# A change to a kernel

A Trainium2 kernel in raw Bass. Each change is traced through the code before it is run; then its result is given, and at the end why.

## The inputs

From the reference program:

~~~python
kernel_name = 'mk_adaln_ffn_d1_seqx_r4_e95f4a'
_drawn_inputs = setup_inputs
def setup_inputs(seed: int=0):
    np.random.seed(seed)
    _w = jnp.asarray
    def _rec_inputs():
        import jax
        import jax.numpy as jnp
        _rk = jax.random.key(seed)
        x = -7.109e-05 + 0.9999 * jax.random.normal(jax.random.fold_in(_rk, 1), (64, 64, 1024), jnp.float32)
        _lenS = 64 - jax.random.randint(jax.random.fold_in(_rk, 7), (64,), 0, max(1, 64 // 4) + 1, jnp.int32)
        _lenS2 = 64 - jax.random.randint(jax.random.fold_in(_rk, 8), (64,), 0, max(1, 64 // 4) + 1, jnp.int32)
        itok_B_0_15 = jax.random.randint(jax.random.fold_in(_rk, 11), (64,), 0, 16, jnp.int32)
        return (x, itok_B_0_15)
    x, itok_B_0_15 = _rec_inputs()
    def _L0_cond_setup():
        import jax, jax.numpy as jnp
        import numpy as np
        B, C, T = (64, 64, 1024)
        S, D = (16, 64)
        key = jax.random.key(seed)
        k1, k2, k3 = jax.random.split(key, 3)
        x = jax.random.normal(k1, (B, C, T), dtype=jnp.float32)
        condition = jax.random.randint(k2, (B,), 0, S, dtype=jnp.int64)
        bound = float(np.sqrt(6.0 / C))
        weights = jax.random.uniform(k3, (S, C, D), dtype=jnp.float32, minval=-bound, maxval=bound)
        return {'x': x, 'condition': condition, 'weights': weights}
    _L0_cond_all = _L0_cond_setup()
    _L0_cond_in = {k: v for k, v in _L0_cond_all.items() if k in ('weights',)}
    del _L0_cond_all
    def _L0_ffn_setup():
        import jax, jax.numpy as jnp
        import numpy as np
        BATCH, SEQ, D = (2, 512, 1024)
        K, TOPK, RANK = (64, 16, 16)
        ALPHA = 32.0
        SCALING = ALPHA / RANK
        key = jax.random.key(seed)
        k1, k2, k3, k4 = jax.random.split(key, 4)
        x = jax.random.normal(k1, (BATCH, SEQ, D), dtype=jnp.float32)
        A = jax.random.normal(k2, (K, RANK, D), dtype=jnp.float32) * 0.02
        B = jax.random.normal(k3, (K, D, RANK), dtype=jnp.float32) * 0.02
        Wr = jax.random.normal(k4, (K, D), dtype=jnp.float32) * 0.02
        return {'x': x, 'A': A, 'B': B, 'Wr': Wr}
    _L0_ffn_all = _L0_ffn_setup()
    _L0_ffn_in = {k: v for k, v in _L0_ffn_all.items() if k in ('A', 'B', 'Wr')}
    del _L0_ffn_all
    return {'x': x, 'itok_B_0_15': itok_B_0_15, 'L0_cond_weights': _L0_cond_in['weights'], 'L0_ffn_A': _L0_ffn_in['A'], 'L0_ffn_B': _L0_ffn_in['B'], 'L0_ffn_Wr': _L0_ffn_in['Wr']}
def setup_inputs(seed=0):
    import zlib
    import numpy as np
    out = dict(_drawn_inputs(seed))
    spreads = {}
    factors = {}
    for name, (base, spread) in spreads.items():
        noise = np.random.default_rng([zlib.crc32(name.encode()), seed]).standard_normal(out[name].shape)
        drawn = base * np.exp(spread * noise) if base else spread * noise
        out[name] = jnp.asarray(drawn.astype(out[name].dtype))
    for name, factor in factors.items():
        out[name] = (out[name] * factor).astype(out[name].dtype)
    return out
~~~

## The kernel

This version passes the check below. Parts that the changes do not touch are left out, as marked.

~~~python
from collections import deque
from contextlib import ExitStack
import concourse.bass as bass
from concourse import mybir
F32 = mybir.dt.float32
F32R = mybir.dt.float32r
I32 = mybir.dt.int32
ALU = mybir.AluOpType
AXIS = mybir.AxisListType
ACT = mybir.ActivationFunctionType
NS = 4
# ... lines 12 to 21 stand in the diff
USES2 = ["G12", "G11", "S2", "S3", "G22", "S1", "S4"]
CHAIN = {"P5", "P3", "P7", "P4", "Q6", "Q7", "Q4", "Q3"}
INTO = {"Q2": (4, 0), "Q1": (4, 0), "Q6": (4, 1), "Q7": (0, 1), "Q4": (0, 0), "Q5": (0, 1), "Q3": (4, 1)}
# ... lines 25 to 32 stand in the diff
         4: ((4, 1), (5, 1)), 5: ((6, 1), (7, 1))}
COND0_ORDER = [t for step in range(6) for t in COND0[step]]
# ... lines 35 to 41 stand in the diff
    if m == 1:
        return [("T1", c) for c in LATE[j]]
# ... lines 44 to 49 left out
        return [("T3", c) for c in (((0, 1), (2, 3), (), ()) if s == 0 else EARLY)[j]]
    if m == 5:
# ... lines 52 to 63 stand in the diff
    at, before, holder, nth = {}, {}, {}, {}
    def take(name, s, c):
        k = spare.popleft()
        at[name, s, c], before[name, s, c], holder[k] = k, holder.get(k), (name, s, c)
        nth[name, s, c] = len(nth) + 1
    def give(name, s):
        spare.extend(at[name, s, c] for c in range(4))
    for c in range(4):
        take("y21", 0, c)
    for s in range(NS):
# ... lines 74 to 85 left out
        for m in range(7):
# ... lines 87 to 94 stand in the diff
            spare.extend(range(NO, NO + 4))
    last = {k: [key for key, place in at.items() if place == k and key[1] == 0][-1] for k in (NO + 4, NO + 5)}
    return at, before, nth, last
AT, BEFORE, NTH, LAST_XO = places()
def tile_done(s, m, j):
# ... lines 100 to 124 stand in the diff
    return 5 + COND0_ORDER.index((i, a))
def rows_all(s, r, a):
    return 4 if (s, r, a) == (0, 0, 1) else rows_number(s, 4 * r + 3, a)
# ... lines 128 to 134 stand in the diff
        def sb(name, shape, dt):
# ... lines 136 to 138 left out
        def sem(name):
            return ctx.enter_context(nc.semaphore(name))
        R = sb("R", [128, 2, 8, 512], F32)
        Cq = sb("Cq", [128, 4, 4, 512], F32)
        Op = sb("Op", [128, NO, 2, 512], F32R)
        Wt = sb("Wt", [128, NW, 2, 512], F32R)
        Q = sb("Q", [128, 8, 1024], F32)
        u = sb("u", [128, 4, 512], F32)
        with nc.sbuf_tensor("BR", [128, 3, 4, 512], F32) as BR:
# ... lines 148 to 150 left out
        with nc.sbuf_tensor("xc", [128, 2, 1024], F32) as xc:
# ... lines 152 to 167 left out
        Pb = pb("Pb", [128, 4, 512])
# ... lines 169 to 171 left out
        p_first, p_second, p_cond, p_two = sem("p_first"), sem("p_second"), sem("p_cond"), sem("p_two")
# ... lines 173 to 175 left out
        a_s, a_sc, a_exp, a_sg, a_wr = sem("a_s"), sem("a_sc"), sem("a_exp"), sem("a_sg"), sem("a_wr")
        v_lo = {name: sem(f"v_lo_{name}") for name in [*USES1, "y12", *USES2]}
        v_wlo = sem("v_wlo")
        v_prod = {name: sem(f"v_{name}") for name in ("P1", "P6", "P7", "P4")}
        v_t1, v_t2, v_t3, v_t4 = sem("v_t1"), sem("v_t2"), sem("v_t3"), sem("v_t4")
        v_asum = sem("v_asum")
# ... lines 182 to 189 stand in the diff
        l_x0 = [[sem(f"l_x0{i}{a}") for a in range(2)] for i in range(8)]
        l_x1 = [sem(f"l_x1{n}") for n in range(4)]
        l_an = [[sem(f"l_an{i}{t}") for t in range(2)] for i in range(8)]
        l_b = [sem(f"l_b{i}") for i in range(4)]
        l_xc = [sem(f"l_xc{i}") for i in range(2)]
        l_w = [sem(f"l_w{i}") for i in range(8)]
        l_q = [sem(f"l_q{i}") for i in range(8)]
        o_q = [sem(f"o_q{i}") for i in range(8)]
# ... lines 198 to 204 stand in the diff
        Wa = xc[:, 0, :].rearrange("p (v d) -> p v d", d=64)
# ... lines 206 to 209 left out
        def s2_place(s, c):
# ... lines 211 to 238 stand in the diff
            return y(k, c, c + 1)[:, 0, :]
        def unit_source(n):
            m, j = n // 4, n % 4
            if m < 7:
                return (Q[:, j, 512:1024], Q[:, j, 0:512], Cq[:, 2, j, :], Q[:, j, 512:1024], Q[:, j, 0:512],
                        Q[:, j + 4, 0:512], Q[:, j + 4, 512:1024])[m]
            return (u[:, j, :], BR[:, 0, j, :], BR[:, 0, j, :], BR[:, 1, j, :], u[:, j, :], BR[:, 0, j, :],
                    BR[:, 2, j, :])[m - 7]
        def w_landed(n):
# ... lines 248 to 255 stand in the diff
            if name == "y12":
# ... lines 257 to 274 stand in the diff
        def x0_load(e, i, a):
# ... lines 276 to 285 left out
        def _(e):
            which_regs = [e.alloc_register(f"w{b}") for b in range(8)]
            loaded = [UNITS]
            def weights_load(used):
                while loaded[0] < BASE[NS] and loaded[0] - NW < used:
                    n = loaded[0]
                    k, had = n % NW, n - NW
# ... lines 293 to 308 stand in the diff
                for b in range(8):
                    i, h = 4 * half + b // 2, b % 2
                    e.wait_ge(p_cond, rows_number(s - 1, i, 0 if s > 1 or i < 4 else 1))
# ... lines 312 to 314 left out
            def x_load(s, i):
                k, n = i % 2, 8 * s + i
                if i >= 2:
                    e.wait_ge(p_cond, rows_number(s, i - 2, 0))
# ... lines 319 to 325 stand in the diff
            def q_load(s, i):
                n = 8 * s + i
                e.dma_start(Q[:, i, :], xf[128 * n:128 * n + 128, :]).then_inc(l_q[i], 16)
# ... lines 329 to 354 left out
            for s in range(NS):
                more = s + 1 < NS
                for m in range(7):
# ... lines 358 to 367 stand in the diff
                            e.dma_start(raws[q].rearrange("p a b -> p (a b)"),
                                        B[(1, 1, 0, 0)[q], (0, 1, 1, 0)[q]]).then_inc(l_b[q], 16)
                        if s and 8 <= step < 16:
                            if step < 12:
                                e.wait_ge(o_q[step - 8], 16 * s)
# ... lines 373 to 386 left out
                        if more and step in (24, 26):
                            x_load(s + 1, (step - 24) // 2)
                        if s == 0:
                            unit_store(4 + step)
# ... lines 391 to 404 stand in the diff
                                row = 128 * (8 * s + 4 + 2 * n)
                                e.dma_start(of[row:row + 256, lo:hi].rearrange("(i p) n -> p i n", p=128),
                                            Q[:, 4 + 2 * n:6 + 2 * n, lo:hi]).then_inc(o_two[n], 16)
                        elif name in ("Q1", "Q5", "Q3"):
                            e.wait_ge(v_out, out_done(s, m, i))
# ... lines 410 to 419 left out
        def _(e):
# ... lines 421 to 460 left out
            def second(s, m, i):
# ... lines 462 to 471 stand in the diff
                            e.wait_ge(v_wlo, n + 1)
                    for a, z in ((0, 0), (0, 1), (1, 0)):
                        t = e.matmul(Pb[:, i, :], part((USES2[m], s, c), a)[:, 128 * i:128 * i + 128], Wt[:, k, z, :],
                                     start=fresh and (c, a, z) == (0, 0, 0), stop=(c, a) == (3, 1),
# ... lines 476 to 496 stand in the diff
                t.then_inc(p_two, 1)
            def score(name, s, a, begin):
                for c in range(4):
                    e.wait_ge(v_lo[name], 4 * s + c + 1)
# ... lines 501 to 517 left out
            for s in range(NS):
                more = s + 1 < NS
# ... lines 520 to 561 left out
                                cond_half(0, x0[i], i, a)
# ... lines 563 to 574 stand in the diff
                                cond_half(s + 1, xc[:, k % 2, :], k, a)
        @block.scalar
        def _(e):
            def place_free(key):
                if BEFORE[key]:
                    e.wait_ge(*operand_used(*BEFORE[key]))
                elif AT[key] == NO + 4:
                    e.wait_ge(v_wbd, 16)
                elif NO <= AT[key] < NO + 4:
# ... lines 584 to 598 stand in the diff
                    e.wait_ge(o_t[n % NW], 16 * (n // NW))
                e.copy(Wt[:, n % NW, 0, :], unit_source(n)).then_inc(a_whi, 1)
            def cond_copy(s, i, a):
                v = rows_number(s, i, a)
                e.wait_ge(p_cond, v)
# ... lines 604 to 628 left out
            def hi_second(name, s, c):
# ... lines 630 to 632 left out
                elif name == "G11":
                    e.wait_ge(v_gate[3], 4 * s + c + 1)
                elif name == "S2":
# ... lines 636 to 651 stand in the diff
            x1_load(e, 3)
            e.dma_start(Q[64:128, 0, 512:1024], A[0, 64:128, 512:1024]).then_inc(l_an[0][1], 16)
# ... lines 654 to 682 left out
            for s in range(NS):
                more = s + 1 < NS
                for m, name in enumerate(FIRST):
                    for j in range(4):
                        if s == 0:
# ... lines 688 to 693 left out
                                e.wait_ge(l_b[3], 16)
# ... lines 695 to 702 stand in the diff
                            if h:
# ... lines 704 to 719 left out
                        if (m, j) in ((2, 3), (4, 3) if s else (5, 0)):
                            h = 2 * s + (m > 3)
                            e.wait_ge(p_gturn, h + 1)
                            if s:
                                e.wait_ge(v_gate[3 if h % 2 else 0], 4 * s)
                            elif h == 0:
                                e.wait_ge(v_wr, 1)
                            e.copy(SG[:, h % 2, :], T[:, :, :].rearrange("p a n -> p (a n)")).then_inc(a_sg, 1)
                        if name in a_prod and (s == 0 or j % 2):
# ... lines 729 to 735 stand in the diff
                            e.copy(Cq[:, {"P2": 1, "P1": 0, "P5": 3, "P3": 2}[name], j + 1 - n:j + 1, :],
                                   Pb[:, j + 1 - n:j + 1, :]).then_inc(a_prod[name], n)
# ... lines 738 to 740 left out
                for m in range(7):
                    for i in range(steps(s, m)):
                        step = 4 * m + i
                        if s == 0 and m < 6:
# ... lines 745 to 753 left out
                                e.wait_ge(v_bsum["T1b"], i + 1)
# ... lines 755 to 764 stand in the diff
        def _(e):
            def add(to, one, two, on, op=ALU.add, n=1):
                e.tensor_tensor(to, one, two, op).then_inc(on, n)
# ... lines 768 to 803 stand in the diff
            def sum_t1(s):
                e.wait_ge(v_lo["y11"], 4 * s + 4)
# ... lines 806 to 817 left out
            def sums_a(j):
                A11, A12, A21, S1 = Q[:, j, 0:512], Q[:, j, 512:], Q[:, j + 4, 0:512], Cq[:, 2, j, :]
# ... lines 820 to 841 left out
            def sum_s2(s, c):
                e.wait_ge(v_gate[0], 4 * s + c + 1)
                e.wait_ge(v_gate[3], 4 * s + c + 1)
# ... lines 845 to 851 stand in the diff
                which = [e.snap(r, min_val=0, max_val=15) for r in first_regs]
                for b in range(8):
                    i, h = 4 * half + b // 2, b % 2
# ... lines 855 to 897 left out
            def drain_first(s, m, j):
# ... lines 899 to 901 left out
                name, P = FIRST[m], Pb[:, j + 1 - n:j + 1, :]
                if name == "P1":
                    e.wait_ge(a_prod["P1"], 4 * s + j + 1)
                    e.wait_ge(a_prod["P2"], 4 * s + j + 1)
                    to = Cq[:, 1, j + 1 - n:j + 1, :]
                    add(to, P, to, v_prod["P1"], n=n)
                elif name in v_prod:
# ... lines 909 to 911 left out
                    to = Cq[:, q, j + 1 - n:j + 1, :]
                    add(to, P, to, v_prod[name], n=n)
            def drain_second(s, m, i):
# ... lines 915 to 917 left out
                tile, half = INTO[name][0] + i, INTO[name][1]
                to, P = Q[:, tile - 1:tile + 1, 512 * half:512 * half + 512], Pb[:, i - 1:i + 1, :]
                e.wait_ge(p_second, tile_done2(s, m, i))
                e.wait_ge(l_q[tile - 1], 16 * (s + 1))
                e.wait_ge(l_q[tile], 16 * (s + 1))
# ... lines 923 to 937 stand in the diff
            for c in range(4):
                lo("y21", 0, c)
# ... lines 940 to 947 left out
            for s in range(NS):
                for m in range(7):
                    for j in range(4):
# ... lines 951 to 955 left out
                        if m != 4:
# ... lines 957 to 964 stand in the diff
                            else:
# ... lines 966 to 1004 left out
                        if (s, m, j) == (0, 0, 3):
# ... lines 1006 to 1020 stand in the diff
                                add(u[:, c, :], u[:, c, :], BR[:, 0, c, :], v_bsum["T4b"], ALU.subtract)
                            if step in (3, 4, 5, 6):
                                n = step - 3
                                e.wait_ge(v_wlo, 33 + n)
# ... lines 1025 to 1031 left out
                        if m == 0:
# ... lines 1033 to 1035 left out
                            e.wait_ge(v_gate[1], 4 * s + c + 1)
                            add(q[0], q[0], q[1], v_s1)
                            if c == 3:
                                e.wait_ge(v_s1, 4 * s + 1)
                                sum_s2(s, 0)
# ... lines 1041 to 1048 stand in the diff
                                    sum_s2(s, c + 1)
# ... lines 1050 to 1056 stand in the diff
                        elif s + 1 < NS:
                            lo("y21", s + 1, c)
                        drain_second(s, m, c)
def kernel(x, itok_B_0_15, L0_cond_weights, L0_ffn_A, L0_ffn_B, L0_ffn_Wr):
# ... lines 1061 to 1072 left out
    for name, a in given.items():
        a = np.ascontiguousarray(a)
        arrays[f"in_{name}"] = a
        args.append(nc.dram_tensor(f"in_{name}", a.shape, mybir.dt.from_np(a.dtype), kind="ExternalInput").ap())
    args.append(nc.dram_tensor("out_0", (64, 64, 1024), F32, kind="ExternalOutput").ap())
# ... lines 1078 to 1080 left out
~~~

## The check

Each version is built for the chip and then run in the instruction-level simulator with its race detector on. The run must end, and the outputs must be finite and agree with the reference within bounds. A version can fail by a data race, a semaphore race, a deadlock, NaN or inf, wrong values, a read of memory that it has not written, or a refusal by the build. The simulator fills memory that was never written with NaN and refuses most reads of bytes that still belong to an earlier tile.

## Change 1, to the kernel above

~~~diff
--- before.py
+++ after.py
@@ -12,10 +12,15 @@
 NW = 9
 NO = 8
 UNITS = 56
-BASE = [0, 56, 115, 174, 233]
 WARM = 11
 SPREAD = [1, 3, 4, 7, 16, 18, 20, 22]
 SENT = -3.4028234663852886e38
+TWO = [(), (4, 6), (4, 6), (4, 6)]
+LEVEL = (4, 6)
+USED = [[*range(28)] + [n for m in range(7) for n in (
+    range(56 + 7 * LEVEL.index(m), 63 + 7 * LEVEL.index(m)) if m in TWO[s] else range(28 + 4 * m, 32 + 4 * m))]
+    for s in range(NS)]
+BASE = [sum(len(u) for u in USED[:s]) for s in range(NS + 1)]
 FIRST = ["P2", "P1", "P5", "P3", "P6", "P7", "P4"]
 SECOND = ["Q2", "Q1", "Q6", "Q7", "Q4", "Q5", "Q3"]
 USES1 = ["y21", "y11", "T1", "y22", "T2", "T3", "T4"]
@@ -25,8 +30,9 @@
 FORMS = ["b11", "b21", "t2", "t1", "t3", "b22", "t4"]
 BANK2 = [1, 0, 1, 2, 1, 2, 1]
 INTO2 = [(0, 0), (0, 0), (0, 1), (1, 1), (1, 1), (0, 1), (1, 0)]
+SUMS2 = ["t1", "t2", "t3", "t4"]
 MADE = [0, 6, 1, 4, 2, 3, 5]
-MADE_AT = [0, 2, 4, 6, 12, 13, 15]
+MADE_AT = {4: [20, 21, 22, 23, 24, 25, 26], 6: [0, 2, 4, 6, 12, 13, 15]}
 HEAD = [(0, 0, 0), (0, 0, 1), (1, 0, 0), (1, 0, 1), (2, 0, 0), (0, 1, 0), (1, 1, 0), (2, 0, 1), (3, 0, 0), (2, 1, 0),
         (3, 1, 0), (3, 0, 1)]
 COND0 = {0: ((0, 0), (1, 0)), 1: ((2, 0), (3, 0)), 2: ((4, 0), (5, 0)), 3: ((6, 0), (7, 0)),
@@ -35,7 +41,14 @@
 EARLY, LATE = ((0, 1), (2,), (3,), ()), ((), (0,), (1,), (2, 3))
 NONE = ((), (), (), ())
 def steps(s, m):
-    return 7 if s and m == 6 else 4
+    return 7 if m in TWO[s] else 4
+def cond_step(s, m, i):
+    step = 4 * m + i
+    if s + 1 == NS or i > 3:
+        return None
+    if s == 0:
+        return SPREAD.index(step) if step in SPREAD else None
+    return step // 3 if step in range(2, 24, 3) else None
 def splits_first(s, m, j):
     if m == 0:
         return [("y11", c) for c in (((), (), (0, 1), (2, 3)) if s == 0 else EARLY)[j]]
@@ -52,12 +65,16 @@
         return [("T4", c) for c in EARLY[j]]
     return [("G12", j)]
 def splits_second(s, m, c):
-    if m < 5 or m == 5 and s == 0:
+    if m == 3 and 4 in TWO[s]:
+        return [("G22", k) for k in ((0, 1), (2,), (3,), (4,))[c]]
+    if m == 4 and 4 in TWO[s]:
+        return [("G22", c + 5)] if c < 2 else [("S1", c - 2)] if c < 6 else []
+    if m == 5 and 6 in TWO[s]:
+        return [("S4", k) for k in ((0,), (1, 2), (3,), (4,))[c]]
+    if m == 6 and 6 in TWO[s]:
+        return [("S4", c + 5)] if c < 2 else [("y21", c - 2)] if c < 6 and s + 1 < NS else []
+    if m < 6:
         return [(USES2[m + 1], c)]
-    if m == 5:
-        return [("S4", k) for k in ((0,), (1, 2), (3,), (4,))[c]]
-    if s:
-        return [("S4", c + 5)] if c < 2 else [("y21", c - 2)] if c < 6 and s + 1 < NS else []
     return [("y21", c)] if s + 1 < NS else []
 def places():
     spare = deque([*range(NO), NO + 4, NO + 5])
@@ -87,8 +104,8 @@
             for i in range(steps(s, m)):
                 for name, c in splits_second(s, m, i):
                     take(name, s + (name == "y21"), c)
-                if s and m == 6:
-                    spare.append(at["S4", s, i])
+                if m in TWO[s]:
+                    spare.append(at[USES2[m], s, i])
                 elif i == 3:
                     give(USES2[m], s)
         if s == 0:
@@ -100,25 +117,34 @@
     return 49 * s + 7 * m + (j + 1 if j < 3 else 7)
 def chunk_done(s, m, c):
     return 49 * s + 7 * m + 4 + c
+def chunk_done2(s, m, c):
+    return 7 * sum(k not in TWO[r] for r in range(s + 1) for k in range(7 if r < s else m)) + 4 + c
 def tile_done2(s, m, i):
-    return tile_done(s, m, i) - 7 * max(s - 1, 0)
-def chunk_done2(s, m, c):
-    return chunk_done(s, m, c) - 7 * max(s - 1, 0)
-def form_done(s, k):
-    return 7 * (s - 1) + k + 1
+    return chunk_done2(s, m, 0) - 4 + (i + 1 if i < 3 else 7)
+def form_done(s, m, k):
+    return 7 * level_before(s, m) + k + 1
+def level_before(s, m):
+    return sum(len(TWO[r]) for r in range(s)) + TWO[s].index(m)
 def split_done(name, s, c):
-    return 4 * s + c + 1 if name != "S4" or s == 0 else 7 * s - 3 + c + 1
+    m = USES2.index(name) if name in USES2 else 0
+    return sum(steps(r, m) for r in range(s)) + c + 1
+def outs():
+    order = []
+    for s in range(NS):
+        for m in range(7):
+            if m in TWO[s]:
+                order += [(s, m, 0, 0), (s, m - 1, 3, 1), *((s, m, i, 0) for i in range(1, 7))]
+            elif m + 1 in TWO[s]:
+                order += [(s, m, i, r) for i, r in ((0, 0), (1, 0), (0, 1), (1, 1), (2, 0), (3, 0), (2, 1))]
+            else:
+                order += [(s, m, i, 0) for i in range(4)]
+    return {key: n + 1 for n, key in enumerate(order)}
+OUTS = outs()
 def out_done(s, m, i, r=0):
-    if s == 0:
-        return 4 * m + i + 1
-    base = 28 + 35 * (s - 1)
-    return base + (28 + i if m == 6 else 20 + 2 * i - i % 2 + 2 * r if m == 5 else 4 * m + i) + 1
+    return OUTS[s, m, i, r]
 def unit_use(n):
     s = max(s for s in range(NS) if BASE[s] <= n)
-    return s, n - BASE[s]
-def unit_kept(n):
-    s, i = unit_use(n)
-    return i + 4 if s and i >= 52 else i
+    return s, USED[s][n - BASE[s]]
 def rows_number(s, i, a):
     if s:
         return 16 * s + 2 * i + 2 - a
@@ -128,7 +154,7 @@
 def f(t):
     return t.bitcast(F32)
 def adaln_ffn(nc, x, cond, wts, A, B, Wr, ident, out):
-    Wd = nc.dram_tensor("Wd", (UNITS + 7, 128, 1024), F32, kind="Internal").ap()
+    Wd = nc.dram_tensor("Wd", (UNITS + 14, 128, 1024), F32, kind="Internal").ap()
     xf = x.rearrange("b c t -> (b c) t")
     of = out.rearrange("b c t -> (b c) t")
     with ExitStack() as ctx:
@@ -182,8 +208,8 @@
         v_bsum = {name: sem(f"v_{name}") for name in ("T1b", "T2b", "T3b", "T4b")}
         v_gate = [sem(f"v_gate{q}") for q in range(4)]
         v_s1, v_s2, v_s3, v_s4 = sem("v_s1"), sem("v_s2"), sem("v_s3"), sem("v_s4")
-        v_two, v_twow, v_twolo = sem("v_two"), sem("v_twow"), sem("v_twolo")
-        a_twohi = sem("a_twohi")
+        v_two = sem("v_two")
+        v_wsum, v_made, a_made = sem("v_wsum"), sem("v_made"), sem("a_made")
         v_out, v_top, v_wbd, v_wr = sem("v_out"), sem("v_top"), sem("v_wbd"), sem("v_wr")
         g_zero = sem("g_zero")
         l_cn, l_id, l_wr = sem("l_cn"), sem("l_id"), sem("l_wr")
@@ -198,7 +224,7 @@
         l_t = [sem(f"l_t{i}") for i in range(NW)]
         o_t = [sem(f"o_t{i}") for i in range(NW)]
         o_two = [sem("o_two0"), sem("o_two1")]
-        o_form = [sem("o_form0"), sem("o_form1")]
+        o_made = [sem("o_made0"), sem("o_made1")]
         block = ctx.enter_context(nc.Block())
         raws = [BR[:, 0], BR[:, 1], BR[:, 2], u]
         x0 = [raws[i // 2][:, 2 * (i % 2):2 * (i % 2) + 2, :].rearrange("p a b -> p (a b)") for i in range(8)]
@@ -211,28 +237,37 @@
             return u[:, c, :] if s else R[:, 1, 4 + c, :]
         def part(key, a):
             k = AT[key]
-            if key[0] == "S4" and key[1]:
+            if key[0] in USES2 and USES2.index(key[0]) in TWO[key[1]]:
                 return (Op[:, k, a, :] if k < NO else Ox[:, k - NO, a, :]).rearrange("p (c n) -> p c n", n=256)
             return Op[:, k, a, :] if k < NO else Ox[:, k - NO, a, :] if k < NO + 4 else Xo[:, k - NO - 4, a, :]
         def quarter(block, name):
             c, n = {"b11": (0, 0), "b12": (0, 1), "b21": (1, 0), "b22": (1, 1), "t1": (0, 1), "t2": (0, 0),
                     "t3": (1, 1), "t4": (1, 0)}[name]
             return block[:, 2 * c:2 * c + 2, 256 * n:256 * n + 256]
-        def weight2(k):
+        def weight2(m, k):
             c, n = [(0, 0), (1, 0), (1, 1), (0, 0), (0, 1), (1, 0), (1, 1)][k]
-            return raws[2][:, 2 * c:2 * c + 2, 256 * n:256 * n + 256]
-        def made(k, a):
-            return xc[:, MADE.index(k) % 2, 512 * a:512 * a + 512].rearrange("p (c n) -> p c n", n=256)
-        def out2(r):
-            t, n = INTO2[r]
-            return Q[:, 4 + 2 * n:6 + 2 * n, 512 + 256 * t:768 + 256 * t]
+            return (u if m == 4 else raws[2])[:, 2 * c:2 * c + 2, 256 * n:256 * n + 256]
+        def made(m, n):
+            return raws[1][:, 2 * (n % 2):2 * (n % 2) + 2, :].rearrange("p a n -> p (a n)") if m == 4 else xc[:, n % 2, :]
+        def made_before(m):
+            return 7 * LEVEL.index(m)
+        def stored(m, n):
+            return o_made[n % 2], 16 * (n // 2 + 1) + (64, 48)[n % 2] * LEVEL.index(m)
+        def made_part(m, n, a):
+            return made(m, n)[:, 512 * a:512 * a + 512].rearrange("p (c n) -> p c n", n=256)
+        def out2(m, r):
+            (tile, half), (t, n) = INTO[SECOND[m]], INTO2[r]
+            at = 512 * half + 256 * t
+            return Q[:, tile + 2 * n:tile + 2 * n + 2, at:at + 256]
+        def places2(m):
+            return (Cq[:, 1, :, :], Cq[:, 3, :, :]) if m == 4 else (Cq[:, 2, :, :], u[:, :, :])
         def source(name, s, c):
             if s == 0 and name == "y21":
                 return banks[c]
             if name == "S2":
                 return s2_place(s, c)
-            if name == "S4" and s:
-                return quarter(Cq[:, 2 if FORMS[c][0] == "b" else 3, :, :], FORMS[c])
+            if name in USES2 and USES2.index(name) in TWO[s]:
+                return quarter(places2(USES2.index(name))[FORMS[c][0] == "t"], FORMS[c])
             if name in ("G12", "G22", "G11", "S1", "S3", "S4"):
                 return Cq[:, {"G12": 2, "G22": 1, "G11": 3, "S1": 0, "S3": 3, "S4": 2}[name], c, :]
             k = {"y11": 0, "T1": 0, "T2": 0, "y21": 1, "T4": 1, "y12": 2, "T3": 2, "y22": 3}[name]
@@ -248,8 +283,8 @@
             return 16 * len([i for i in range(UNITS, n + 1) if i % NW == n % NW])
         def w_used(n):
             s, i = unit_use(n)
-            if s and i >= 52:
-                return p_two, form_done(s, i - 52)
+            if i >= UNITS:
+                return p_two, form_done(s, LEVEL[(i - UNITS) // 7], (i - UNITS) % 7)
             m, j = i // 4, i % 4
             return (p_first, tile_done(s, m, j)) if m < 7 else (p_second, chunk_done2(s, m - 7, j))
         def operand_used(name, s, c):
@@ -257,18 +292,18 @@
                 return p_score, 7 * s + 4 + c
             if name in USES1:
                 return p_first, chunk_done(s, USES1.index(name), c)
-            if name == "S4" and s:
-                return p_two, form_done(s, c)
+            if USES2.index(name) in TWO[s]:
+                return p_two, form_done(s, USES2.index(name), c)
             return p_second, chunk_done2(s, USES2.index(name), c)
         def bank_read(s, m, j, second):
             if second and m or not second and not m:
                 s, m, second = (s, m - 1, True) if second else (s - 1, 6, True)
             else:
                 m, second = (6, False) if second else (m - 1, False)
-            if second and m == 6 and s:
-                return v_out, (out_done(s, 6, 1), out_done(s, 6, 6), out_done(s, 6, 5), out_done(s, 5, 3, 1))[j]
+            if second and m in TWO[s]:
+                return v_out, (out_done(s, m, 1), out_done(s, m, 6), out_done(s, m, 5), out_done(s, m - 1, 3, 1))[j]
             if second:
-                return v_out, out_done(s, m, j, 1)
+                return v_out, out_done(s, m, j)
             return (v_prod if FIRST[m] in v_prod else a_prod)[FIRST[m]], 4 * s + j + 1
         def an_landed(i, a):
             return (l_an[i][0], 16) if i >= 4 else (l_an[i][a], 32 if (i, a) == (0, 1) else 16)
@@ -293,16 +328,20 @@
                     e.wait_ge(*w_used(had))
                     if had < UNITS:
                         e.wait_ge(o_t[k], 16 * (had // NW + 1))
-                    i = unit_kept(n)
+                    i = unit_use(n)[1]
                     if n < BASE[2] and i < UNITS:
                         e.wait_ge(o_t[i % NW], 16 * (i // NW + 1))
                     elif n < BASE[2]:
-                        e.wait_ge(o_form[MADE.index(i - UNITS) % 2], 16 * (MADE.index(i - UNITS) // 2 + 1))
+                        m, at = LEVEL[(i - UNITS) // 7], MADE.index((i - UNITS) % 7)
+                        e.wait_ge(*stored(m, at))
                     e.dma_start(f(Wt[:, k, :, :]).rearrange("p a b -> p (a b)"), Wd[i]).then_inc(l_t[k], 16)
                     loaded[0] += 1
             def unit_store(n):
                 e.wait_ge(v_wlo, n + 1)
                 e.dma_start(Wd[n], f(Wt[:, n % NW, :, :]).rearrange("p a b -> p (a b)")).then_inc(o_t[n % NW], 16)
+            def made_store(m, n):
+                e.wait_ge(v_made, made_before(m) + n + 1)
+                e.dma_start(Wd[UNITS + 7 * LEVEL.index(m) + MADE[n]], made(m, n)).then_inc(o_made[n % 2], 16)
             def cond_weights(s, half):
                 e.load(which_regs, cnd[0:1, 16 * s + 8 * half:16 * s + 8 * half + 8])
                 which = [e.snap(r, min_val=0, max_val=15) for r in which_regs]
@@ -319,7 +358,7 @@
                 elif s > 1:
                     e.wait_ge(p_cond, rows_number(s - 1, 6 + i, 0))
                     if s == 2:
-                        e.wait_ge(o_form[i], (64, 48)[i])
+                        e.wait_ge(*stored(6, 6 - i))
                 else:
                     e.wait_ge(*operand_used(*LAST_XO[NO + 4 + k]))
                 e.dma_start(xc[:, k, :], xf[128 * n:128 * n + 128, :]).then_inc(l_xc[k], 16)
@@ -358,10 +397,8 @@
                     for j in range(4):
                         step = 4 * m + j
                         weights_load(BASE[s] + step)
-                        if s == 1 and step - 1 in MADE_AT:
-                            n = MADE_AT.index(step - 1)
-                            e.wait_ge(v_twolo, n + 1)
-                            e.dma_start(Wd[UNITS + MADE[n]], xc[:, n % 2, :]).then_inc(o_form[n % 2], 16)
+                        if s == 1 and step - 1 in MADE_AT[6]:
+                            made_store(6, MADE_AT[6].index(step - 1))
                         if s == 0 and 6 <= step < 10:
                             q = 9 - step
                             e.wait_ge(a_rows, max(rows_all(0, q // 2, 0), rows_all(0, q // 2, 1)))
@@ -391,14 +428,16 @@
                 for m, name in enumerate(SECOND):
                     for i in range(steps(s, m)):
                         step = 4 * m + i
-                        weights_load(BASE[s] + 28 + 4 * m + (i if s and m == 6 else 0))
+                        weights_load(BASE[s] + USED[s].index(UNITS + 7 * LEVEL.index(m) + i if m in TWO[s] else 28 + 4 * m))
+                        if s == 0 and step - 1 in MADE_AT[4]:
+                            made_store(4, MADE_AT[4].index(step - 1))
                         if s == 0 and m < 6:
                             unit_store(32 + step)
-                        if more and step in (SPREAD if s == 0 else range(2, 24, 3)):
-                            k = SPREAD.index(step) if s == 0 else step // 3
+                        k = cond_step(s, m, i)
+                        if k is not None:
                             if k + 2 < 8:
                                 x_load(s + 1, k + 2)
-                        if s and m == 6:
+                        if m == 6 and m in TWO[s]:
                             if i in (1, 5, 6):
                                 e.wait_ge(v_out, out_done(s, 6, i))
                                 n, lo, hi = {1: (0, 512, 768), 5: (1, 512, 1024), 6: (0, 768, 1024)}[i]
@@ -462,10 +501,10 @@
                 fresh = SECOND[m] not in CHAIN
                 e.wait_ge(*bank_read(s, m, i, True))
                 for c in range(4):
-                    n = BASE[s] + 28 + 4 * m + c
+                    n = BASE[s] + USED[s].index(28 + 4 * m + c)
                     k = n % NW
                     if i == 0:
-                        e.wait_ge(v_lo[USES2[m]], 4 * s + c + 1)
+                        e.wait_ge(v_lo[USES2[m]], split_done(USES2[m], s, c))
                         if s:
                             e.wait_ge(l_t[k], w_landed(n))
                         else:
@@ -476,21 +515,22 @@
                                      skip_group_check=not fresh)
                     if i == 3 or c == 3:
                         t.then_inc(p_second, 1)
-            def two(s, k):
-                at = (BASE[s] + 52 + k) % NW
-                e.wait_ge(v_lo["S4"], split_done("S4", s, k))
-                e.wait_ge(l_t[at], w_landed(BASE[s] + 52 + k))
+            def two(s, m, k):
+                n = BASE[s] + USED[s].index(UNITS + 7 * LEVEL.index(m) + k)
+                at = n % NW
+                e.wait_ge(v_lo[USES2[m]], split_done(USES2[m], s, k))
+                e.wait_ge(l_t[at], w_landed(n))
                 if k == 0:
-                    e.wait_ge(v_out, out_done(s, 5, 1, 1))
+                    e.wait_ge(v_out, out_done(s, m - 1, 1, 1))
                 elif k == 3:
-                    e.wait_ge(v_out, out_done(s, 5, 3, 1))
+                    e.wait_ge(v_out, out_done(s, m - 1, 2, 1))
                 elif k > 1:
-                    e.wait_ge(v_out, out_done(s, 6, {2: 0, 4: 2, 5: 3, 6: 4}[k]))
+                    e.wait_ge(v_out, out_done(s, m, {2: 0, 4: 2, 5: 3, 6: 4}[k]))
                 for i in range(2):
                     for c in range(2):
                         for a, z in ((0, 0), (0, 1), (1, 0)):
                             t = e.matmul(Pb[:, BANK2[k], 256 * i:256 * i + 256],
-                                         part(("S4", s, k), a)[:, c, 128 * i:128 * i + 128],
+                                         part((USES2[m], s, k), a)[:, c, 128 * i:128 * i + 128],
                                          Wt[:, at, z, 256 * c:256 * c + 256],
                                          start=k in (0, 1, 3) and (i, c, a, z) == (0, 0, 0, 0),
                                          stop=(c, a) == (1, 1), skip_group_check=True)
@@ -563,12 +603,12 @@
                 for m in range(7):
                     for i in range(steps(s, m)):
                         step = 4 * m + i
-                        if s and m == 6:
-                            two(s, i)
+                        if m in TWO[s]:
+                            two(s, m, i)
                         else:
                             second(s, m, i)
-                        if more and step in (SPREAD if s == 0 else range(2, 24, 3)):
-                            k = SPREAD.index(step) if s == 0 else step // 3
+                        k = cond_step(s, m, i)
+                        if k is not None:
                             e.wait_ge(l_w[k], 32 * (s + 1))
                             e.wait_ge(l_xc[k % 2], 16 * (4 * s + k // 2 + 1 + (k % 2 == 0)))
                             for a in (1, 0):
@@ -584,15 +624,16 @@
                     e.wait_ge(v_wlo, UNITS)
             def hi(name, s, c):
                 e.copy(part((name, s, c), 0), source(name, s, c)).then_inc(a_hi, 1)
-            def made_hi(n):
-                k = MADE[n]
+            def made_hi(m, n):
                 if n >= 2:
-                    e.wait_ge(o_form[n % 2], 16 * (n // 2))
+                    e.wait_ge(*stored(m, n - 2))
+                elif m == 6:
+                    e.wait_ge(p_cond, rows_number(1, 6 + n, 0))
                 else:
-                    e.wait_ge(p_cond, rows_number(1, 6 + n, 0))
+                    e.wait_ge(v_wlo, 52)
                 if n > 2:
-                    e.wait_ge(v_twow, n - 2)
-                e.copy(made(k, 0).bitcast(F32R), weight2(k)).then_inc(a_twohi, 1)
+                    e.wait_ge(v_wsum, 4 * LEVEL.index(m) + n - 2)
+                e.copy(made_part(m, n, 0).bitcast(F32R), weight2(m, MADE[n])).then_inc(a_made, 1)
             def unit_hi(n):
                 if n >= NW:
                     e.wait_ge(*w_used(n - NW))
@@ -636,16 +677,16 @@
                     e.wait_ge(v_s2, 4 * s + c + 1)
                 elif name == "S3":
                     e.wait_ge(v_s3, 4 * s + c + 1)
+                elif name == "G22" and (4 not in TWO[s] or FORMS[c][0] == "b"):
+                    e.wait_ge(v_gate[1], 4 * s + 4)
                 elif name == "G22":
-                    e.wait_ge(v_gate[1], 4 * s + c + 1)
+                    e.wait_ge(v_two, 4 * level_before(s, 4) + SUMS2.index(FORMS[c]) + 1)
                 elif name == "S1":
                     e.wait_ge(v_s1, 4 * s + c + 1)
-                elif name == "S4" and s == 0:
-                    e.wait_ge(v_s4, c + 1)
-                elif name == "S4" and FORMS[c][0] == "b":
-                    e.wait_ge(v_s4, 4 * s + 4)
+                elif name == "S4" and (6 not in TWO[s] or FORMS[c][0] == "b"):
+                    e.wait_ge(v_s4, 4 * s + 4 if s else c + 1)
                 elif name == "S4":
-                    e.wait_ge(v_two, 4 * s - 4 + {"t3": 1, "t2": 2, "t1": 3, "t4": 4}[FORMS[c]])
+                    e.wait_ge(v_two, 4 * level_before(s, 6) + SUMS2.index(FORMS[c]) + 1)
                 hi(name, s, c)
             e.dma_start(Wa, wts).then_inc(l_xc[0], 16)
             x1_load(e, 1)
@@ -695,8 +736,8 @@
                             unit_hi(n)
                         for key in splits_first(s, m, j):
                             hi_first(key[0], s, key[1])
-                        if s == 1 and 4 * m + j in MADE_AT:
-                            made_hi(MADE_AT.index(4 * m + j))
+                        if s == 1 and 4 * m + j in MADE_AT[6]:
+                            made_hi(6, MADE_AT[6].index(4 * m + j))
                         if (m, j) in ((1, 3), (3, 3) if s else (4, 0)):
                             h = 2 * s + (m > 1)
                             e.wait_ge(v_top, 10 * h + 3)
@@ -729,7 +770,7 @@
                             n = 2 if s else 1
                             e.wait_ge(p_first, tile_done(s, m, j))
                             if s:
-                                e.wait_ge(v_lo["S4"], split_done("S4", s - 1, j if s == 1 else 6))
+                                e.wait_ge(v_lo["S4"], split_done("S4", s - 1, steps(s - 1, 6) - 1))
                             elif name == "P3":
                                 e.wait_ge(v_wlo, 9 + j)
                                 e.wait_ge(v_asum, 4 * j + 3)
@@ -755,10 +796,12 @@
                             elif m == 5:
                                 e.wait_ge(l_b[2], 16)
                             unit_hi(32 + step)
+                        if s == 0 and step in MADE_AT[4]:
+                            made_hi(4, MADE_AT[4].index(step))
                         for name, c in splits_second(s, m, i):
                             hi_second(name, s + (name == "y21"), c)
-                        if more and step in (SPREAD if s == 0 else range(2, 24, 3)):
-                            k = SPREAD.index(step) if s == 0 else step // 3
+                        k = cond_step(s, m, i)
+                        if k is not None:
                             for a in (1, 0):
                                 cond_copy(s + 1, k, a)
         @block.vector
@@ -768,36 +811,42 @@
             def lo(name, s, c):
                 e.wait_ge(a_hi, NTH[name, s, c])
                 add(part((name, s, c), 1), source(name, s, c), f(part((name, s, c), 0)), v_lo[name], ALU.subtract)
-            def made_lo(n):
-                k = MADE[n]
-                e.wait_ge(a_twohi, n + 1)
-                add(made(k, 1).bitcast(F32R), weight2(k), made(k, 0), v_twolo, ALU.subtract)
-                a11, a12, a21, a22 = (raws[2][:, 2 * c:2 * c + 2, 256 * h:256 * h + 256]
-                                      for h in range(2) for c in range(2))
+            def made_lo(m, n):
+                e.wait_ge(a_made, made_before(m) + n + 1)
+                add(made_part(m, n, 1).bitcast(F32R), weight2(m, MADE[n]), made_part(m, n, 0), v_made, ALU.subtract)
+                a11, a12, a21, a22 = weight2(m, 0), weight2(m, 1), weight2(m, 4), weight2(m, 6)
                 if n == 1:
-                    e.wait_ge(v_wlo, UNITS)
-                    add(a21, a11, a21, v_twow, ALU.subtract)
+                    if m == 6:
+                        e.wait_ge(v_wlo, UNITS)
+                    add(a21, a11, a21, v_wsum, ALU.subtract)
                 elif n == 2:
-                    e.wait_ge(v_twolo, 3)
-                    e.wait_ge(v_twow, 1)
-                    add(a22, a22, a21, v_twow, ALU.subtract)
-                    e.wait_ge(v_twow, 2)
-                    add(a11, a22, a11, v_twow)
-                    add(a12, a12, a22, v_twow, ALU.subtract)
-            def sums_two(s, n):
-                b, t = Cq[:, 2, :, :], Cq[:, 3, :, :]
-                if n == 0:
-                    e.wait_ge(v_s4, 4 * s + 4)
-                    e.wait_ge(v_lo["S3"], 4 * s + 4)
-                    add(quarter(t, "t3"), quarter(b, "b22"), quarter(b, "b12"), v_two, ALU.subtract)
-                elif n == 1:
-                    e.wait_ge(v_two, 4 * s - 3)
-                    add(quarter(t, "t2"), quarter(t, "t3"), quarter(b, "b11"), v_two)
-                elif n == 2:
-                    add(quarter(t, "t1"), quarter(b, "b12"), quarter(b, "b11"), v_two, ALU.subtract)
+                    e.wait_ge(v_made, made_before(m) + 3)
+                    e.wait_ge(v_wsum, 4 * LEVEL.index(m) + 1)
+                    add(a22, a22, a21, v_wsum, ALU.subtract)
+                    e.wait_ge(v_wsum, 4 * LEVEL.index(m) + 2)
+                    add(a11, a22, a11, v_wsum)
+                elif n == 3:
+                    add(a12, a12, a22, v_wsum, ALU.subtract)
+            def sums_two(s, m, name):
+                b, to = places2(m)
+                n = 4 * level_before(s, m)
+                if name == "t1":
+                    if m == 4:
+                        e.wait_ge(v_gate[1], 4 * s + 4)
+                        e.wait_ge(v_lo["S3"], 4 * s + 2)
+                    else:
+                        e.wait_ge(v_s4, 4 * s + 4)
+                    add(quarter(to, "t1"), quarter(b, "b12"), quarter(b, "b11"), v_two, ALU.subtract)
+                elif name == "t2":
+                    e.wait_ge(v_two, n + 1)
+                    add(quarter(to, "t2"), quarter(b, "b22"), quarter(to, "t1"), v_two, ALU.subtract)
+                elif name == "t3":
+                    if m == 4:
+                        e.wait_ge(v_lo["S3"], 4 * s + 4)
+                    add(quarter(to, "t3"), quarter(b, "b22"), quarter(b, "b12"), v_two, ALU.subtract)
                 else:
-                    e.wait_ge(v_two, 4 * s - 2)
-                    add(quarter(t, "t4"), quarter(b, "b21"), quarter(t, "t2"), v_two, ALU.subtract)
+                    e.wait_ge(v_two, n + 2)
+                    add(quarter(to, "t4"), quarter(b, "b21"), quarter(to, "t2"), v_two, ALU.subtract)
             def unit_lo(n):
                 e.wait_ge(a_whi, n + 1)
                 add(Wt[:, n % NW, 1, :], unit_source(n), f(Wt[:, n % NW, 0, :]), v_wlo, ALU.subtract)
@@ -845,7 +894,9 @@
                 if s == 0:
                     e.wait_ge(v_t3, 1)
                 elif s == 1:
-                    e.wait_ge(v_wlo, 45 + c)
+                    e.wait_ge(v_made, 7)
+                else:
+                    e.wait_ge(v_lo["S4"], split_done("S4", s - 1, 6))
                 add(s2_place(s, c), Cq[:, 0, c, :], Cq[:, 3, c, :], v_s2, ALU.subtract)
             def cond_first(half):
                 e.load(first_regs, cnd[0:1, 8 * half:8 * half + 8])
@@ -923,15 +974,30 @@
                 if name in ("Q1", "Q5", "Q3"):
                     e.wait_ge(v_out, out_done(s, {"Q1": 0, "Q5": 3, "Q3": 2}[name], i))
                 add(to, P, to, v_out, n=2)
-                if s and name == "Q5":
-                    to = Q[:, 3 + i:5 + i, 512:1024]
-                    e.wait_ge(v_out, out_done(s, 2, i))
-                    add(to, P, to, v_out, n=2)
-            def drain_two(s, r):
-                e.wait_ge(p_two, form_done(s, r))
-                before = {1: 0, 4: 3, 5: 2}
-                e.wait_ge(v_out, out_done(s, 6, before[r]) if r in before else out_done(s, 5, 1 if r in (0, 6) else 3, 1))
-                add(out2(r), Pb[:, BANK2[r], :].rearrange("p (i n) -> p i n", n=256), out2(r), v_out)
+                if m + 1 in TWO[s]:
+                    tile, half = INTO[SECOND[m + 1]][0] + i, INTO[SECOND[m + 1]][1]
+                    if name == "Q5":
+                        e.wait_ge(v_out, out_done(s, 2, i))
+                    if i == 1:
+                        to = Q[:, tile - 1:tile + 1, 512 * half:512 * half + 512]
+                        add(to, P, to, v_out, n=2)
+                    else:
+                        to = Q[:, tile - 1, 512 * half:512 * half + 512]
+                        add(to, Pb[:, 2, :], to, v_out)
+            def drain_two(s, m, r):
+                e.wait_ge(p_two, form_done(s, m, r))
+                if r in (1, 4, 5):
+                    e.wait_ge(v_out, out_done(s, m, {1: 0, 4: 3, 5: 2}[r]))
+                elif r in (0, 6):
+                    e.wait_ge(v_out, out_done(s, m - 1, 1, 1))
+                else:
+                    e.wait_ge(v_out, out_done(s, m - 1, 3, 1))
+                to = out2(m, r)
+                add(to, Pb[:, BANK2[r], :].rearrange("p (i n) -> p i n", n=256), to, v_out)
+                if r == 0:
+                    tile, half = INTO[SECOND[m]]
+                    to = Q[:, tile + 3, 512 * half:512 * half + 512]
+                    add(to, Pb[:, 3, :], to, v_out)
             first_regs = [e.alloc_register(f"v{b}") for b in range(8)]
             e.wait_ge(l_cn, 16)
             cond_first(0)
@@ -957,8 +1023,8 @@
                             for name, c in splits_first(s, m, j):
                                 if (name, m) != ("G12", 6):
                                     lo(name, s, c)
-                        if s == 1 and 4 * m + j in MADE_AT:
-                            made_lo(MADE_AT.index(4 * m + j))
+                        if s == 1 and 4 * m + j in MADE_AT[6]:
+                            made_lo(6, MADE_AT[6].index(4 * m + j))
                         if m == 0 and j == 3:
                             if s:
                                 sum_t1(s)
@@ -1006,15 +1072,17 @@
                             sum_t1(0)
                 for m in range(7):
                     for c in range(steps(s, m)):
-                        if s and m == 6:
+                        if m in TWO[s]:
                             for name, k in splits_second(s, m, c):
                                 lo(name, s + (name == "y21"), k)
-                            drain_two(s, c)
+                            drain_two(s, m, c)
                             continue
                         step = 4 * m + c
                         q = [Cq[:, k, c, :] for k in range(4)]
                         if s == 0 and m < 6:
                             unit_lo(32 + step)
+                            if step in MADE_AT[4]:
+                                made_lo(4, MADE_AT[4].index(step))
                             if m == 2:
                                 e.wait_ge(v_wlo, 29 + c)
                                 e.wait_ge(v_bsum["T2b"], c + 1)
@@ -1041,8 +1109,15 @@
                         elif m < 6:
                             for name, k in splits_second(s, m, c):
                                 lo(name, s, k)
-                            if s and (m, c) in ((4, 1), (4, 2), (4, 3), (5, 0)):
-                                sums_two(s, 4 * m + c - 17)
+                            if s:
+                                if m == 2:
+                                    e.wait_ge(v_lo["G12"], 4 * s + c + 1)
+                                    e.wait_ge(v_lo["S2"], 4 * s + c + 1)
+                                    add(q[2], q[2], s2_place(s, c), v_s4, ALU.subtract)
+                                for k, name in {(2, 2): ((4, "t1"),), (2, 3): ((4, "t2"), (4, "t3")), (3, 1): ((4, "t4"),),
+                                                (3, 2): ((6, "t1"),), (3, 3): ((6, "t2"),), (5, 0): ((6, "t3"),),
+                                                (5, 1): ((6, "t4"),)}.get((m, c), ()):
+                                    sums_two(s, k, name)
                             if m == 1:
                                 if c < 3:
                                     e.wait_ge(v_s1, 4 * s + c + 2)
@@ -1050,7 +1125,7 @@
                                 e.wait_ge(v_lo["G11"], 4 * s + c + 1)
                                 e.wait_ge(v_s2, 4 * s + c + 1)
                                 add(q[3], q[1], s2_place(s, c), v_s3, ALU.subtract)
-                            elif m == 3:
+                            elif m == 3 and s == 0:
                                 e.wait_ge(v_lo["G12"], 4 * s + c + 1)
                                 e.wait_ge(v_lo["S2"], 4 * s + c + 1)
                                 add(q[2], q[2], s2_place(s, c), v_s4, ALU.subtract)
~~~

### Trace

1. The diff, hunk by hunk.
   - Constants: `TWO`, `LEVEL`, `USED`, a computed `BASE`, `SUMS2`, and `MADE_AT` as a dict with steps 20..26 for level 4.
   - `steps`, `cond_step`, `splits_second`, `places`: second product m=4 (Q4, operand G22) also runs as seven forms for s>=1.
   - `chunk_done2`, `form_done`, `split_done`, `outs`: counts for `p_second`, `p_two`, `v_lo`, `v_out`.
   - `Wd` grows to 70 units. Semaphores `v_wsum`, `v_made`, `a_made`, `o_made` replace the old four names.
   - Helpers: level 4 weights lie in `u`, made pieces in `raws[1]`; level 6 keeps `raws[2]` and `xc`.
   - Sync queue: `made_store` at s=0 and s=1. Tensor: `two(s, m, k)` and the unit indices.
   - Scalar: `made_hi(m, n)`, called at s=0 for level 4. Vector: `made_lo(m, n)`, `sums_two`, `drain_two`, the split last drain, and the S4 sum moved to m=2 for s>=1.

2. Unit indices. `USED[0]` has 56 entries. For s>=1 there are 28 + 5*4 + 2*7 = 62, so `BASE` = 0, 56, 118, 180, 242. Unit 56 stands at index 44, hence n=100 for s=1; unit 63 stands at index 55, n=111. `Wd` index tops out at 69 of 70. These close.

3. Store counts. `stored(m, n)` gives 16*(n//2+1), plus 64 or 48 for level 6. Level 4 stores n=0,2,4,6 on `o_made[0]` (64) and 1,3,5 on `o_made[1]` (48). The offsets match if all seven stores happen.

4. Does `raws[1]` collide with `Ox`? The allocation lines are left out. If `Ox` reuses the start of `BR`, as the `v_wlo, UNITS` wait of `place_free` suggests, slots 10 and 11 would cover `BR[:, 1]`. After s=0 the spare queue holds the four S4 slots, then 8..11. In s=1, y11 takes the S4 slots and T1 takes 8..11, slots 10 and 11 at step 7. Before that, Scalar passes `made_hi(6, 2)` at step 4, which waits `o_made[0]` >= 80, and `made_hi(6, 3)` at step 6, which waits `o_made[1]` >= 64. Both totals need every level 4 store plus one more. The overlap would be ordered by those lines.

5. Are the sources free at s=0 step 20? `made_hi(4, 0)` waits `v_wlo` >= 52, so units 40..43, which read `BR[:, 1]`, and 44..47, which read `u`, are split. Vector increments `v_wlo` to 52 at step 19, before it needs anything from step 20. No cycle there.

6. In-place sums of `u`. With `MADE` = 0,6,1,4,2,3,5 the quarter a21 changes after n=1, a22 and a11 after n=2 behind `v_made` 3, and a12 after n=3. The Scalar waits on `v_wsum` are n-2: 1 for n=3, 2 for n=4, 3 for n=5, 4 for n=6. Each piece reads its quarter after the right change. By n=3 `v_wsum` reaches 4, so these waits are met.

7. How often does each engine run the level 4 trip? The constant is `4: [20, 21, 22, 23, 24, 25, 26]`, seven steps, with step = 4*m + i.
   - Scalar: `if s == 0 and step in MADE_AT[4]:` stands beside the `m < 6` block, so it runs at steps 20..26, n=0..6.
   - Sync: `if s == 0 and step - 1 in MADE_AT[4]:` also stands alone, at steps 21..27, n=0..6.
   - Vector: `if s == 0 and m < 6:` encloses `unit_lo(32 + step)` and, one level deeper, `if step in MADE_AT[4]:` with `made_lo(4, ...)`. With m at most 5, step is at most 23. Only n=0,1,2,3 run.

8. Is `made_lo(4, 4..6)` called elsewhere? The only other call is `made_lo(6, MADE_AT[6].index(...))` under `s == 1`. The omitted lines are unchanged; the old `made_lo(n)` took one argument, so an untouched line cannot call the new two-argument form as required. After step 23, `v_made` stands at 4, with increments from nowhere else until s=1.

9. Following the queues through m=6 of s=0, by hand.
   - Step 24: Scalar `made_hi(4, 4)` waits `stored(4, 2)` = `o_made[0]` >= 32 and `v_wsum` >= 2. Stores n=0 and n=2 need `v_made` 1 and 3, so this passes, and `a_made` becomes 5. Sync at step 24 stores n=3 on `v_made` >= 4, which passes.
   - Step 25: Scalar `made_hi(4, 5)` waits `stored(4, 3)` = `o_made[1]` >= 32 and passes; `a_made` is 6. Sync step 25 calls `made_store(4, 4)`: `e.wait_ge(v_made, made_before(m) + n + 1)` is 0+4+1 = 5. The value is 4, so Sync stops.
   - Step 26: Scalar `made_hi(4, 6)` waits `stored(4, 4)` = `o_made[0]` >= 48. Only stores n=0 and n=2 have been issued, giving 32. Scalar stops before `hi_second("y21", 1, 2)`.

10. Can Vector run on into s=1 and lift `v_made` to 5? At m=6 of s=0 it takes `elif s + 1 < NS: lo("y21", s + 1, c)`. For c=2, `lo` waits `a_hi` >= `NTH["y21", 1, 2]`, whose increment comes from the Scalar copy just behind the stuck wait. Vector stops there. Even past it, `made_lo(6, 0)` waits `a_made` >= 8, and Scalar holds at 6. Nothing can supply the fifth increment.

11. Does anything fail before step 26? At s=0, `OUTS` counts the plain 4*m+i+1, `chunk_done2` is the old 7*m+4+c, and the G22 wait becomes `v_gate[1]` >= 4, already implied by first-phase results when m=3 is reached. `drain_second` adds its extra work only when `m + 1 in TWO[s]`, and `TWO[0]` is empty. The missing low halves would also leave wrong weights in `Wd`, but no such piece is stored before the stop.

12. Level 4 drains, briefly. For s>=1, `out2(4, r)`, the split last drain and the `OUTS` order would matter only after step 26 of s=0, so they cannot be met first.

13. Forecast. The fault is certain on every schedule: seven pieces are announced by Scalar and awaited by Sync, but Vector finishes only four, because its call is nested under `m < 6`. Sync waits for `v_made` 5, Scalar for `o_made[0]` 48, Vector for `a_hi`, so the run cannot end. A hang is expected, ahead of any value error.

Verdict before the run: it deadlocks (chance of passing: 2 in 100).

### Result

The version deadlocked.

~~~text
DeadlockException: Deadlock detected!
simulate(): machine quiescent with 19 timeline(s) still parked — deadlock:
  Core 0: DVE waits for ACT, ACT waits for SP, SP waits for DVE.
  Core 0: DVE is stuck at I-7895 (TensorTensor, kernel.py:810): a_hi (Sem107) is 62 and must be >= 63. ACT I-6232 (TensorCopy, kernel.py:626) would add 1, but comes 3 instructions after I-6228, where ACT is stuck; 195 more instructions would add to it.
  Core 0: ACT is stuck at I-6228 (EventSemaphore, just before kernel.py:636): o_made0 (Sem254) is 32 and must be >= 48. SP I-420 (DMACopy
~~~

## Trying a fix

Steps 7 to 10 already found this fault. The DVE, ACT, SP ring is theirs: `o_made0` 32 against 48 is `stored(4, 4)`, and `a_hi` 62 against 63 is the split behind it. The message is cut at SP, which likely waits for `v_made` 5.

~~~diff
--- before.py
+++ after.py
@@ -1082,6 +1082,7 @@
                         if s == 0 and m < 6:
                             unit_lo(32 + step)
-                            if step in MADE_AT[4]:
-                                made_lo(4, MADE_AT[4].index(step))
+                        if s == 0 and step in MADE_AT[4]:
+                            made_lo(4, MADE_AT[4].index(step))
+                        if s == 0 and m < 6:
                             if m == 2:
                                 e.wait_ge(v_wlo, 29 + c)
~~~

Vector now makes the low halves at steps 20 to 26, so `v_made` reaches 7 and the two `o_made` semaphores reach 64 and 48. Each `made_hi(4, n)` waits for a store that Sync issues one step earlier, and Vector keeps its former order up to step 23. The new risk is what the hang hid: the level 4 drains, the reuse of `BR[:, 1]` and `u`, and the moved sums in s = 1. Their counts agree where printed, so a pass is more likely than not. Chance of passing: 77 in 100.

The patched version passed the check.

The run confirms that with `made_lo` outside the `m < 6` block the ring is gone and the values agree with the reference in the simulator (not run on a chip). It does not prove each level 4 hunk alone. The sentence above the run, "Each `made_hi(4, n)` waits for a store", is false for n = 0 and 1, which wait for `v_wlo` 52. The patch cures the fault and gives up no part of the change.

## Why change 1 failed

The rule comes from the code: a wait needs an increment that is issued, and nothing still reachable supplies the missing one, so a chip would hang as well (not run); the Trainium skill's page "Debugging Trainium Hangs" lists unsatisfiable semaphore waits as a cause. Before the change the pieces were made only in the first products of s = 1, where `made_lo` stood under the same step test as its Scalar partner.

The trace in hindsight. The forecast was right. Step 7 decided it, by comparing the steps 20..26 with the enclosing `m < 6`; steps 9 and 10 then gave the waits of the cycle. Step 4 rested on left-out allocation lines, and said so; step 8 argued partly from lines not printed. Step 13 says that Scalar announces seven pieces; seven are coded, but Scalar stops before the seventh copy, with `a_made` at 6 as step 10 says. The result confirms the values 32 and 48 of step 9 and the Vector stop of step 10. The level 4 drains, which step 12 left unexamined for s>=1, passed the simulator in the patched version, which leaves them unchanged.

To carry over. When a change adds a producer, a consumer and a store driven by one list of steps on several engines, count the trips of each under its enclosing condition; a range test such as `m < 6` around only one of them leaves the others waiting when it cuts off steps of the list.
